# Rework of the fp32 matmuls as three-term float32r split products, with shared SBUF and PSUM tags, DRAM spill of hidden activations and down weights, and a Silu activation

A Trainium2 kernel in Tile, reviewed for correctness before it was run.

## The reference

~~~python
import numpy as np
import jax
import jax.numpy as jnp
def _softmax(x, axis=-1):
    return jax.nn.softmax(x, axis=axis)
def _gelu(x):
    return jax.nn.gelu(x, approximate=True)
def _silu(x):
    return jax.nn.silu(x)
def _sigmoid(x):
    return jax.nn.sigmoid(x)
def _layernorm(x, axis=-1, eps=1e-05):
    m = jnp.mean(x, axis=axis, keepdims=True)
    v = jnp.var(x, axis=axis, keepdims=True)
    return (x - m) / jnp.sqrt(v + eps)
def _scatter_add(tgt, idx, src, axis=0):
    return tgt.at[idx].add(src)
def _segment_sum(src, seg, n):
    return jax.ops.segment_sum(src, seg, n)
kernel_name = 'mk_prb_d1_jaxref_r8_c7faed'
def setup_inputs(seed: int=0):
    np.random.seed(seed)
    _w = jnp.asarray
    def _L0_attn_setup():
        import jax, jax.numpy as jnp
        import numpy as np
        N_STATE = 64
        SEQ_L = 512
        BATCH, HCH = (16, 64)
        DT_MIN, DT_MAX = (0.001, 0.1)
        def _make_DPLR_HiPPO(N):
            P = np.sqrt(1 + 2 * np.arange(N))
            A = P[:, None] * P[None, :]
            A = np.tril(A) - np.diag(np.arange(N))
            nhippo = -A
            p = 0.5 * np.sqrt(2 * np.arange(1, N + 1) + 1.0)
            q = 2 * p
            S = nhippo + p[:, None] * q[None, :]
            Lambda, V = np.linalg.eig(S)
            Vc = V.conj().T
            p_t = Vc @ p
            q_t = Vc @ q.conj()
            return (Lambda, p_t, q_t, Vc)
        def _ri(z):
            return np.stack([z.real, z.imag], axis=-1).astype(np.float32)
        def _cplx(x_ri):
            return x_ri[..., 0] + 1j * x_ri[..., 1]
        def _s4_kernel(Lambda, p, q, B, Ct, step, L):
            Omega = jnp.exp(-2j * jnp.pi * (jnp.arange(L) / L))
            g = 2.0 / step * ((1.0 - Omega) / (1.0 + Omega))
            c = 2.0 / (1.0 + Omega)
            denom = g[:, None] - Lambda[None, :]
            cauchy = lambda v: (v[None, :] / denom).sum(-1)
            k00 = cauchy(Ct.conj() * B)
            k01 = cauchy(Ct.conj() * p)
            k10 = cauchy(q.conj() * B)
            k11 = cauchy(q.conj() * p)
            at_roots = c * (k00 - k01 * (1.0 / (1.0 + k11)) * k10)
            return jnp.fft.ifft(at_roots, L).real
        key = jax.random.key(seed)
        k_u, k_ct, k_b, k_d, k_ls = jax.random.split(key, 5)
        Lambda, p, q, Vc = _make_DPLR_HiPPO(N_STATE)
        u = jax.random.normal(k_u, (BATCH, HCH, SEQ_L), dtype=jnp.float32)
        Ct_ri = jax.random.normal(k_ct, (1, N_STATE, 2), dtype=jnp.float32) / np.sqrt(N_STATE)
        Bp = jax.random.normal(k_b, (N_STATE, 1), dtype=jnp.float32) / np.sqrt(N_STATE)
        D = jax.random.uniform(k_d, (1,), dtype=jnp.float32)
        log_step = jax.random.uniform(k_ls, (1,), dtype=jnp.float32, minval=np.log(DT_MIN), maxval=np.log(DT_MAX))
        return {'u': u, 'Lambda_ri': jnp.asarray(_ri(Lambda)), 'p_ri': jnp.asarray(_ri(p)), 'q_ri': jnp.asarray(_ri(q)), 'Vc_ri': jnp.asarray(_ri(Vc)), 'Ct_ri': Ct_ri, 'Bp': Bp, 'D': D, 'log_step': log_step}
    _L0_attn_in = _L0_attn_setup()
    def _L0_ffn_setup():
        import jax, jax.numpy as jnp
        import numpy as np
        BLOCK = 64
        NF4_CODE = jnp.array([-1.0, -0.6961928009986877, -0.5250730514526367, -0.39491748809814453, -0.28444138169288635, -0.18477343022823334, -0.09105003625154495, 0.0, 0.07958029955625534, 0.16093020141124725, 0.24611230194568634, 0.33791524171829224, 0.44070982933044434, 0.5626170039176941, 0.7229568362236023, 1.0], dtype=jnp.float32)
        def dequant_nf4(q, absmax, shape):
            w = NF4_CODE[q.reshape(-1)]
            w = w.reshape(-1, BLOCK) * absmax[:, None]
            return w.reshape(shape)
        key = jax.random.key(seed)
        ks = jax.random.split(key, 7)
        HD, M = (512, 1792)
        nblk = HD * M // BLOCK
        x = jax.random.normal(ks[0], (2, 256, HD), dtype=jnp.float32)
        gate_q = jax.random.randint(ks[1], (M, HD), 0, 16, dtype=jnp.int32)
        up_q = jax.random.randint(ks[2], (M, HD), 0, 16, dtype=jnp.int32)
        down_q = jax.random.randint(ks[3], (HD, M), 0, 16, dtype=jnp.int32)
        gate_absmax = jax.random.uniform(ks[4], (nblk,), dtype=jnp.float32) * 0.05
        up_absmax = jax.random.uniform(ks[5], (nblk,), dtype=jnp.float32) * 0.05
        down_absmax = jax.random.uniform(ks[6], (nblk,), dtype=jnp.float32) * 0.05
        return {'x': x, 'gate_q': gate_q, 'gate_absmax': gate_absmax, 'up_q': up_q, 'up_absmax': up_absmax, 'down_q': down_q, 'down_absmax': down_absmax}
    _L0_ffn_in = _L0_ffn_setup()
    _d = {'L0_attn_u': _L0_attn_in['u'], 'L0_attn_Lambda_ri': _L0_attn_in['Lambda_ri'], 'L0_attn_p_ri': _L0_attn_in['p_ri'], 'L0_attn_q_ri': _L0_attn_in['q_ri'], 'L0_attn_Vc_ri': _L0_attn_in['Vc_ri'], 'L0_attn_Ct_ri': _L0_attn_in['Ct_ri'], 'L0_attn_Bp': _L0_attn_in['Bp'], 'L0_attn_D': _L0_attn_in['D'], 'L0_attn_log_step': _L0_attn_in['log_step'], 'L0_ffn_gate_q': _L0_ffn_in['gate_q'], 'L0_ffn_gate_absmax': _L0_ffn_in['gate_absmax'], 'L0_ffn_up_q': _L0_ffn_in['up_q'], 'L0_ffn_up_absmax': _L0_ffn_in['up_absmax'], 'L0_ffn_down_q': _L0_ffn_in['down_q'], 'L0_ffn_down_absmax': _L0_ffn_in['down_absmax']}
    _x0 = _d['L0_attn_u']
    _d['L0_attn_u'] = jax.random.normal(jax.random.fold_in(jax.random.key(seed), 1), (4, 512, 512), dtype=_x0.dtype)
    del _x0
    return _d
def reference(L0_attn_u, L0_attn_Lambda_ri, L0_attn_p_ri, L0_attn_q_ri, L0_attn_Vc_ri, L0_attn_Ct_ri, L0_attn_Bp, L0_attn_D, L0_attn_log_step, L0_ffn_gate_q, L0_ffn_gate_absmax, L0_ffn_up_q, L0_ffn_up_absmax, L0_ffn_down_q, L0_ffn_down_absmax):
    def _L0_attn_ref(u, Lambda_ri, p_ri, q_ri, Vc_ri, Ct_ri, Bp, D, log_step):
        import jax, jax.numpy as jnp
        import numpy as np
        N_STATE = 64
        SEQ_L = 512
        BATCH, HCH = (16, 64)
        DT_MIN, DT_MAX = (0.001, 0.1)
        def _make_DPLR_HiPPO(N):
            P = np.sqrt(1 + 2 * np.arange(N))
            A = P[:, None] * P[None, :]
            A = np.tril(A) - np.diag(np.arange(N))
            nhippo = -A
            p = 0.5 * np.sqrt(2 * np.arange(1, N + 1) + 1.0)
            q = 2 * p
            S = nhippo + p[:, None] * q[None, :]
            Lambda, V = np.linalg.eig(S)
            Vc = V.conj().T
            p_t = Vc @ p
            q_t = Vc @ q.conj()
            return (Lambda, p_t, q_t, Vc)
        def _ri(z):
            return np.stack([z.real, z.imag], axis=-1).astype(np.float32)
        def _cplx(x_ri):
            return x_ri[..., 0] + 1j * x_ri[..., 1]
        def _s4_kernel(Lambda, p, q, B, Ct, step, L):
            Omega = jnp.exp(-2j * jnp.pi * (jnp.arange(L) / L))
            g = 2.0 / step * ((1.0 - Omega) / (1.0 + Omega))
            c = 2.0 / (1.0 + Omega)
            denom = g[:, None] - Lambda[None, :]
            cauchy = lambda v: (v[None, :] / denom).sum(-1)
            k00 = cauchy(Ct.conj() * B)
            k01 = cauchy(Ct.conj() * p)
            k10 = cauchy(q.conj() * B)
            k11 = cauchy(q.conj() * p)
            at_roots = c * (k00 - k01 * (1.0 / (1.0 + k11)) * k10)
            return jnp.fft.ifft(at_roots, L).real
        L = u.shape[-1]
        Lambda = _cplx(Lambda_ri)
        p = _cplx(p_ri)
        q = _cplx(q_ri)
        Vc = _cplx(Vc_ri)
        Ct = _cplx(Ct_ri).reshape(-1)
        B = (Vc @ Bp.astype(Vc.dtype)).reshape(-1)
        step = jnp.exp(log_step)[0]
        K = _s4_kernel(Lambda, p, q, B, Ct, step, L).astype(u.dtype)
        n = 2 * L
        y = jnp.fft.irfft(jnp.fft.rfft(u, n=n) * jnp.fft.rfft(K, n=n), n=n)[..., :L]
        return y + D[0] * u
    def _L0_ffn_ref(x, gate_q, gate_absmax, up_q, up_absmax, down_q, down_absmax):
        import jax, jax.numpy as jnp
        import numpy as np
        BLOCK = 64
        NF4_CODE = jnp.array([-1.0, -0.6961928009986877, -0.5250730514526367, -0.39491748809814453, -0.28444138169288635, -0.18477343022823334, -0.09105003625154495, 0.0, 0.07958029955625534, 0.16093020141124725, 0.24611230194568634, 0.33791524171829224, 0.44070982933044434, 0.5626170039176941, 0.7229568362236023, 1.0], dtype=jnp.float32)
        def dequant_nf4(q, absmax, shape):
            w = NF4_CODE[q.reshape(-1)]
            w = w.reshape(-1, BLOCK) * absmax[:, None]
            return w.reshape(shape)
        HD = x.shape[-1]
        M = gate_q.shape[0]
        Wg = dequant_nf4(gate_q, gate_absmax, (M, HD))
        Wu = dequant_nf4(up_q, up_absmax, (M, HD))
        Wd = dequant_nf4(down_q, down_absmax, (HD, M))
        g = jnp.einsum('bsh,mh->bsm', x, Wg)
        u = jnp.einsum('bsh,mh->bsm', x, Wu)
        h = jax.nn.silu(g) * u
        return jnp.einsum('bsm,hm->bsh', h, Wd)
    x = L0_attn_u
    xn = _layernorm(x, axis=-1)
    x = x + _L0_attn_ref(xn, L0_attn_Lambda_ri, L0_attn_p_ri, L0_attn_q_ri, L0_attn_Vc_ri, L0_attn_Ct_ri, L0_attn_Bp, L0_attn_D, L0_attn_log_step) + _L0_ffn_ref(xn, L0_ffn_gate_q, L0_ffn_gate_absmax, L0_ffn_up_q, L0_ffn_up_absmax, L0_ffn_down_q, L0_ffn_down_absmax)
    return x
_drawn_inputs = setup_inputs
def setup_inputs(seed=0):
    import zlib
    import numpy as np
    out = dict(_drawn_inputs(seed))
    spreads = {}
    factors = {'L0_attn_Lambda_ri': 8.0,
     'L0_attn_p_ri': 8.0,
     'L0_attn_q_ri': 8.0,
     'L0_attn_Vc_ri': 8.0,
     'L0_attn_Ct_ri': 8.0,
     'L0_attn_Bp': 8.0,
     'L0_ffn_gate_absmax': 3.802,
     'L0_ffn_up_absmax': 3.832,
     'L0_ffn_down_absmax': 3.833}
    for name, (base, spread) in spreads.items():
        noise = np.random.default_rng([zlib.crc32(name.encode()), seed]).standard_normal(out[name].shape)
        drawn = base * np.exp(spread * noise) if base else spread * noise
        out[name] = jnp.asarray(drawn.astype(out[name].dtype))
    for name, factor in factors.items():
        out[name] = (out[name] * factor).astype(out[name].dtype)
    return out
~~~

## The kernel before

This version passed the check below.

~~~python
from contextlib import ExitStack
import concourse.bass as bass
import concourse.tile as tile
from concourse import mybir
from concourse.masks import make_identity
from concourse._compat import with_exitstack
F32 = mybir.dt.float32
I32 = mybir.dt.int32
AF = mybir.ActivationFunctionType
ALU = mybir.AluOpType
AX = mybir.AxisListType
PSUM = bass.MemoryType.PSUM
P = 128
NTOK = 2048
HD = 512
M = 1792
NS = 64
L = 512
NTB = NTOK // 512
NTT = NTOK // P
NMT = M // P
NC = HD // P
GROUPS = ((0, 1, 2, 3, 4), (5, 6, 7, 8, 9), (10, 11, 12, 13))
EPS = 1e-5
NF4_CODE = (
    -1.0, -0.6961928009986877, -0.5250730514526367, -0.39491748809814453,
    -0.28444138169288635, -0.18477343022823334, -0.09105003625154495, 0.0,
    0.07958029955625534, 0.16093020141124725, 0.24611230194568634, 0.33791524171829224,
    0.44070982933044434, 0.5626170039176941, 0.7229568362236023, 1.0,
)
CHORDS = (
    (0.30380722880363464, 1.1266505718231201), (0.1301555633544922, 0.12570476531982422),
    (0.09966795146465302, 0.014562472701072693), (0.09105003625154495, 0.0),
    (0.08134990185499191, -0.0017696022987365723), (0.0918029397726059, -0.029296517372131348),
    (0.12190717458724976, -0.16882604360580444), (0.2770431637763977, -1.2163453102111816),
)
LOG2E = 1.4426950408889634
LN2_HI = 0.693359375
LN2_LO = -2.12194440054690583e-4
ROUND = 12582912.0
EXP_C = (1 / 5040, 1 / 720, 1 / 120, 1 / 24, 1 / 6, 0.5, 1.0, 1.0)
@with_exitstack
def layernorm_s4_nf4_glu_kernel(
    ctx: ExitStack,
    tc: tile.TileContext,
    x: bass.AP,
    gate_q: bass.AP,
    up_q: bass.AP,
    down_q: bass.AP,
    gate_s: bass.AP,
    up_s: bass.AP,
    down_s: bass.AP,
    s4_cols: bass.AP,
    s4_row: bass.AP,
    trig: bass.AP,
    cos_col: bass.AP,
    dft: bass.AP,
    twist: bass.AP,
    out: bass.AP,
):
    nc = tc.nc
    V, S, G, T = nc.vector, nc.scalar, nc.gpsimd, nc.tensor
    const = ctx.enter_context(tc.tile_pool(name="const", bufs=1))
    work = ctx.enter_context(tc.tile_pool(name="work", bufs=2))
    ps_t = ctx.enter_context(tc.tile_pool(name="ps_t", bufs=2, space=PSUM))
    ps_gu = ctx.enter_context(tc.tile_pool(name="ps_gu", bufs=2, space=PSUM))
    ps_o = ctx.enter_context(tc.tile_pool(name="ps_o", bufs=2, space=PSUM))
    ident = const.tile([P, P], F32, tag="ident", name="ident")
    make_identity(nc, ident)
    xs = [const.tile([P, HD], F32, tag=f"x{t}", name=f"x{t}") for t in range(NTT)]
    xnT = [const.tile([P, NC, 512], F32, tag=f"xnT{b}", name=f"xnT{b}") for b in range(NTB)]
    def load_x(tb):
        for t in range(4 * tb, 4 * tb + 4):
            nc.sync.dma_start(xs[t], x[bass.ts(t, P), :])
    def norm(tb):
        stats = work.tile([P, 4, 6], F32, tag="stats", name=f"stats{tb}")
        mv = work.tile([P, 4, 2], F32, tag="mv", name=f"mv{tb}")
        for j in range(4):
            V.bn_stats(stats[:, j, :], xs[4 * tb + j])
            V.bn_aggr(mv[:, j, :], stats[:, j, :])
        ve = work.tile([P, 4], F32, tag="ve", name=f"ve{tb}")
        sd = work.tile([P, 4], F32, tag="sd", name=f"sd{tb}")
        r0 = work.tile([P, 4], F32, tag="r0", name=f"r0{tb}")
        nt = work.tile([P, 4], F32, tag="nt", name=f"nt{tb}")
        rstd = work.tile([P, 4], F32, tag="rstd", name=f"rstd{tb}")
        V.tensor_scalar(ve, mv[:, :, 1], EPS, None, ALU.add)
        S.activation(sd, ve, AF.Sqrt)
        V.reciprocal(r0, sd)
        V.tensor_tensor(nt, r0, r0, ALU.mult)
        V.tensor_tensor(nt, nt, ve, ALU.mult)
        V.tensor_scalar(nt, nt, -0.5, 1.5, ALU.mult, ALU.add)
        V.tensor_tensor(rstd, r0, nt, ALU.mult)
        for j in range(4):
            t = 4 * tb + j
            xn = work.tile([P, HD], F32, tag="xn", name=f"xn{t}")
            V.tensor_scalar(
                xn, xs[t], mv[:, j, 0:1], rstd[:, j : j + 1], ALU.subtract, ALU.mult
            )
            pt = ps_t.tile([P, NC, P], F32, tag="pt", name=f"pt{t}")
            for c in range(NC):
                T.transpose(pt[:, c, :], xn[:, bass.ts(c, P)], ident)
            S.copy(xnT[tb][:, :, bass.ts(j, P)], pt)
    def dequant(kind, m):
        src_q, src_s, bufs = {
            "g": (gate_q, gate_s, 2), "u": (up_q, up_s, 2), "d": (down_q, down_s, 6),
        }[kind]
        n = f"{kind}{m}"
        q = work.tile([P, 512], I32, tag="q", name=f"q_{n}", bufs=3)
        sc = work.tile([P, 512], F32, tag="sc", name=f"sc_{n}", bufs=3)
        nc.sync.dma_start(q, src_q[m])
        for h in range(2):
            nc.sync.dma_start(
                sc[bass.ts(h, 64), :],
                src_s[2 * m + h : 2 * m + h + 1, :].to_broadcast([64, 512]),
            )
        q7 = work.tile([P, 512], F32, tag="q7", name=f"q7_{n}", bufs=3)
        S.activation(q7, q, AF.Copy, bias=-7.0)
        v = work.tile([P, 8, 512], F32, tag="big", name=f"v_{n}")
        for j, i in enumerate((4, 3, 5, 2, 6, 1, 7, 0)):
            slope, off = CHORDS[i]
            sign = 1.0 if i > 3 else -1.0
            S.activation(
                v[:, j, :], q7, AF.Relu if j < 2 else AF.Copy,
                scale=sign * slope, bias=sign * off,
            )
        V.tensor_tensor(v[:, 0:4, :], v[:, 0:4, :], v[:, 4:8, :], ALU.max)
        V.tensor_tensor(v[:, 0:2, :], v[:, 0:2, :], v[:, 2:4, :], ALU.max)
        V.tensor_tensor(v[:, 0, :], v[:, 0, :], v[:, 1, :], ALU.subtract)
        w = work.tile([P, 512], F32, tag=f"w{kind}", name=f"w_{n}", bufs=bufs)
        G.tensor_tensor(w, v[:, 0, :], sc, ALU.mult)
        return w
    toep = const.tile([P, L], F32, tag="toep", name="toep")
    row = const.tile([P, 66], F32, tag="row", name="row")
    roots = {}
    def s4_roots():
        small = lambda k, name, dt=F32: const.tile([P, k], dt, tag=name, name=name)
        cols = small(136, "cols")
        ccol = small(4, "ccol")
        a = work.tile([P, 8, 512], F32, tag="big", name="s4a")
        nc.sync.dma_start(cols, s4_cols)
        nc.sync.dma_start(row, s4_row.to_broadcast([P, 66]))
        nc.sync.dma_start(ccol, cos_col)
        for j in range(2):
            nc.sync.dma_start(a[:, j, :], trig[j : j + 1, :].to_broadcast([P, 512]))
        ls = row[:, 65:66]
        k, r, y, step, tinv = (small(1, n) for n in ("e_k", "e_r", "e_y", "step", "tinv"))
        e2 = small(1, "e_2", I32)
        V.tensor_scalar(k, ls, LOG2E, ROUND, ALU.mult, ALU.add)
        V.tensor_scalar(k, k, ROUND, None, ALU.subtract)
        V.scalar_tensor_tensor(r, k, -LN2_HI, ls, ALU.mult, ALU.add)
        V.scalar_tensor_tensor(r, k, -LN2_LO, r, ALU.mult, ALU.add)
        V.tensor_scalar(y, r, EXP_C[0], EXP_C[1], ALU.mult, ALU.add)
        for coef in EXP_C[2:]:
            V.tensor_scalar(y, y, r, coef, ALU.mult, ALU.add)
        V.tensor_scalar(e2, k, 127.0, 8388608.0, ALU.add, ALU.mult)
        V.tensor_tensor(step, y, e2.bitcast(F32), ALU.mult)
        V.reciprocal(tinv, step)
        V.tensor_scalar(tinv, tinv, 2.0, None, ALU.mult)
        vb = const.tile([P, 2, NS], F32, tag="vb", name="vb")
        V.tensor_tensor(
            vb,
            cols[:, 8:136].rearrange("p (k r) -> p r k", r=2),
            row[:, 0:NS].unsqueeze(1).to_broadcast([P, 2, NS]),
            ALU.mult,
        )
        bp = const.tile([P, 2, 2], F32, tag="bp", name="bp")
        V.tensor_reduce(bp[:, 0, :], vb, AX.X, ALU.add)
        V.tensor_copy(bp[:, 1, :], cols[:, 2:4])
        u = const.tile([P, 2, 2, 2], F32, tag="u", name="u")
        for j in range(2):
            p1 = const.tile([P, 2, 2], F32, tag=f"p1{j}", name=f"p1{j}")
            p2 = const.tile([P, 2, 2], F32, tag=f"p2{j}", name=f"p2{j}")
            V.tensor_scalar(p1, bp, cols[:, 4 + 2 * j : 5 + 2 * j], None, ALU.mult)
            V.tensor_scalar(p2, bp, cols[:, 5 + 2 * j : 6 + 2 * j], None, ALU.mult)
            V.tensor_tensor(u[:, j, :, 0], p1[:, :, 0], p2[:, :, 1], ALU.add)
            V.tensor_tensor(u[:, j, :, 1], p1[:, :, 1], p2[:, :, 0], ALU.subtract)
        vv = const.tile([P, 4, 2], F32, tag="vv", name="vv")
        uf = u.rearrange("p a b r -> p (a b) r")
        V.tensor_copy(vv[0:NS], uf[0:NS])
        V.tensor_scalar(vv[NS:P, :, 0], uf[NS:P, :, 1], -1.0, None, ALU.mult)
        V.tensor_copy(vv[NS:P, :, 1], uf[NS:P, :, 0])
        nlam = small(2, "nlam")
        V.tensor_scalar(nlam, cols[:, 0:2], -1.0, None, ALU.mult)
        sn, cs, er, ei, t1, t2, rd, inv = (a[:, j, :] for j in range(8))
        V.tensor_scalar(er, cs, nlam[:, 0:1], None, ALU.mult)
        V.tensor_scalar(t1, sn, tinv, None, ALU.mult)
        V.scalar_tensor_tensor(ei, cs, nlam[:, 1:2], t1, ALU.mult, ALU.add)
        V.tensor_tensor(t2, er, er, ALU.mult)
        V.tensor_tensor(t1, ei, ei, ALU.mult)
        V.tensor_tensor(t2, t2, t1, ALU.add)
        V.reciprocal(rd, t2)
        V.tensor_tensor(inv[0:NS], er[0:NS], rd[0:NS], ALU.mult)
        V.scalar_tensor_tensor(inv[NS:P], ei[NS:P], -1.0, rd[NS:P], ALU.mult, ALU.mult)
        pss = ps_t.tile([P, 4, 8], F32, tag="pt", name="pss")
        for r4 in range(4):
            T.matmul(
                pss[:, r4, :], inv[:, bass.ts(r4, P)], vv.rearrange("p j r -> p (j r)"),
                start=True, stop=True,
            )
        ss = const.tile([P, 4, 8], F32, tag="ss", name="ss")
        V.tensor_copy(ss, pss)
        f = lambda i: ss[:, :, i]
        s00r, s00i, s01r, s01i, s10r, s10i, s11r, s11i = (f(i) for i in range(8))
        dr, di, nr, ni, w1, w2, rr, zr, zi, qr, qi, nqi = (
            small(4, n)
            for n in ("dr", "di", "nr", "ni", "w1", "w2", "rr", "zr", "zi", "qr", "qi", "nqi")
        )
        mul = lambda o, i0, i1: V.tensor_tensor(o, i0, i1, ALU.mult)
        add = lambda o, i0, i1: V.tensor_tensor(o, i0, i1, ALU.add)
        sub = lambda o, i0, i1: V.tensor_tensor(o, i0, i1, ALU.subtract)
        mul(dr, s11r, ccol)
        V.tensor_scalar(dr, dr, 1.0, None, ALU.add)
        mul(di, s11i, ccol)
        mul(nr, s01r, s10r)
        mul(w1, s01i, s10i)
        sub(nr, nr, w1)
        mul(ni, s01r, s10i)
        mul(w2, s01i, s10r)
        add(ni, ni, w2)
        mul(w1, dr, dr)
        mul(w2, di, di)
        add(rr, w1, w2)
        V.reciprocal(rr, rr)
        mul(rr, rr, ccol)
        mul(zr, nr, dr)
        mul(w1, ni, di)
        add(zr, zr, w1)
        mul(zr, zr, rr)
        mul(zi, ni, dr)
        mul(w2, nr, di)
        sub(zi, zi, w2)
        mul(zi, zi, rr)
        sub(qr, s00r, zr)
        sub(qi, s00i, zi)
        V.tensor_scalar(nqi, qi, -1.0, None, ALU.mult)
        roots.update(qr=qr, qi=qi, nqi=nqi)
    def s4_toeplitz():
        qr, qi, nqi = roots["qr"], roots["qi"], roots["nqi"]
        b = work.tile([P, 8, 512], F32, tag="big", name="s4b")
        nc.sync.dma_start(b[:, 0:4, 0:256], dft)
        nc.sync.dma_start(b[:, 4:6, :], twist)
        G.tensor_scalar(b[:, 0:4, 256:512], b[:, 0:4, 0:256], -1.0, None, ALU.mult)
        al, be, ar, ai = (b[:, j, :] for j in range(4, 8))
        for r4 in range(4):
            c = bass.ts(r4, P)
            o = slice(r4, r4 + 1)
            V.tensor_scalar(ar[:, c], al[:, c], qr[:, o], None, ALU.mult)
            V.scalar_tensor_tensor(ar[:, c], be[:, c], nqi[:, o], ar[:, c], ALU.mult, ALU.add)
            V.tensor_scalar(ai[:, c], al[:, c], qi[:, o], None, ALU.mult)
            V.scalar_tensor_tensor(ai[:, c], be[:, c], qr[:, o], ai[:, c], ALU.mult, ALU.add)
        pm = ps_t.tile([P, L], F32, tag="pt", name="pm")
        for jb in range(4):
            for r4 in range(4):
                for part, lhsT in enumerate((ar, ai)):
                    T.matmul(
                        pm[:, bass.ts(jb, P)],
                        lhsT[:, bass.ts(r4, P)],
                        b[:, r4, bass.ts((r4 * jb + part) % 4, P)],
                        start=(r4 == 0 and part == 0),
                        stop=(r4 == 3 and part == 1),
                    )
        V.tensor_copy(toep, pm)
        G.affine_select(
            out=toep[:, 0:P], in_=toep[:, 0:P], pattern=[[1, P]], compare_op=ALU.is_ge,
            fill=0.0, base=0, channel_multiplier=-1,
        )
        V.scalar_tensor_tensor(
            toep[:, 0:P], ident, row[:, 64:65], toep[:, 0:P], ALU.mult, ALU.add
        )
    def hidden(m, wg, wu):
        h = work.tile([P, NTOK], F32, tag="h", name=f"h{m}", bufs=6)
        for tb in range(NTB):
            if m == 0 and tb > 0:
                norm(tb)
            pg = ps_gu.tile([P, 512], F32, tag="pg", name=f"pg{m}_{tb}")
            pu = ps_gu.tile([P, 512], F32, tag="pu", name=f"pu{m}_{tb}")
            for ps, w in ((pg, wg), (pu, wu)):
                for c in range(NC):
                    T.matmul(
                        ps, w[:, bass.ts(c, P)], xnT[tb][:, c, :],
                        start=(c == 0), stop=(c == NC - 1),
                    )
            sg = work.tile([P, 512], F32, tag="sg", name=f"sg{m}_{tb}")
            S.activation(sg, pg, AF.Sigmoid)
            gs = work.tile([P, 512], F32, tag="gs", name=f"gs{m}_{tb}")
            V.tensor_tensor(gs, pg, sg, ALU.mult)
            V.tensor_tensor(h[:, bass.ts(tb, 512)], pu, gs, ALU.mult)
        return h
    def down(group, hs, wd):
        first, last = group is GROUPS[0], group is GROUPS[-1]
        for t in range(NTT):
            po = ps_o.tile([P, HD], F32, tag="po", name=f"po{group[0]}_{t}")
            if first:
                for i in range(NC):
                    T.matmul(
                        po[:, i * P : HD],
                        xnT[t // 4][:, i, bass.ts(t % 4, P)],
                        toep[:, 0 : HD - i * P],
                        start=(i == 0), stop=False,
                    )
            for m in group:
                T.matmul(
                    po, hs[m][:, bass.ts(t, P)], wd[m],
                    start=(not first and m == group[0]), stop=(m == group[-1]),
                )
            V.tensor_tensor(xs[t], xs[t], po, ALU.add)
            if last:
                nc.sync.dma_start(out[bass.ts(t, P), :], xs[t])
    load_x(0)
    wg, wu, wd, hs = {}, {}, {}, {}
    norm(0)
    wg[0], wu[0] = dequant("g", 0), dequant("u", 0)
    for tb in range(1, NTB):
        load_x(tb)
    for group in GROUPS:
        for m in group:
            if m + 1 < NMT:
                wg[m + 1], wu[m + 1] = dequant("g", m + 1), dequant("u", m + 1)
            hs[m] = hidden(m, wg[m], wu[m])
            wd[m] = dequant("d", m)
            if m == 1:
                s4_roots()
            if m == 2:
                s4_toeplitz()
        down(group, hs, wd)
def _layouts(a):
    import numpy as np
    def gu_q(q):
        return np.asarray(q).reshape(NMT, P, NC, P).transpose(0, 3, 2, 1).reshape(NMT, P, 512)
    def gu_s(s):
        return (
            np.asarray(s).reshape(NMT, P, NC, 2).transpose(0, 3, 2, 1).reshape(2 * NMT, 512)
        )
    lam, p, q, vc, ct = (
        np.asarray(a[f"L0_attn_{n}_ri"]) for n in ("Lambda", "p", "q", "Vc", "Ct")
    )
    state = np.concatenate(
        [lam, p, ct.reshape(NS, 2), q, vc.reshape(NS, 2 * NS)], axis=1
    )
    row = [np.asarray(a[f"L0_attn_{n}"]).reshape(-1) for n in ("Bp", "D", "log_step")]
    lr = 4 * np.arange(P)[:, None] + np.arange(4)[None, :]
    half = np.pi * lr / L
    th = 2 * np.pi * ((lr[:, :, None] * np.arange(P)) % L) / L
    tw = np.pi * ((lr[:, :, None] * (1 - 2 * np.arange(P))) % (2 * L)) / L
    f = np.float32
    return {
        "x": np.asarray(a["L0_attn_u"]).reshape(NTOK, HD),
        "gate_q": gu_q(a["L0_ffn_gate_q"]),
        "up_q": gu_q(a["L0_ffn_up_q"]),
        "down_q": np.asarray(a["L0_ffn_down_q"]).reshape(HD, NMT, P).transpose(1, 2, 0),
        "gate_s": gu_s(a["L0_ffn_gate_absmax"]),
        "up_s": gu_s(a["L0_ffn_up_absmax"]),
        "down_s": np.asarray(a["L0_ffn_down_absmax"]).reshape(HD, 2 * NMT).transpose(1, 0),
        "s4_cols": np.tile(state, (2, 1)),
        "s4_row": np.concatenate(row)[None, :],
        "trig": np.stack([np.sin(half), np.cos(half)]).transpose(0, 2, 1).reshape(2, L).astype(f),
        "cos_col": np.cos(half).astype(f),
        "dft": np.concatenate([np.cos(th), -np.sin(th)], axis=2).astype(f),
        "twist": (np.stack([np.cos(tw), np.sin(tw)], axis=1) / L).reshape(P, 2, 512).astype(f),
    }
def kernel(**inputs):
    import numpy as np
    import concourse.bacc as bacc
    from concourse.bass_utils import run_bass_kernel_spmd as run
    nc = bacc.Bacc("TRN2", target_bir_lowering=False, num_devices=1)
    arrays, args = {}, []
    for name, v in _layouts(inputs).items():
        v = np.ascontiguousarray(v)
        arrays[f"in_{name}_dram"] = v
        args.append(
            nc.dram_tensor(
                f"in_{name}_dram", v.shape, mybir.dt.from_np(v.dtype), kind="ExternalInput"
            ).ap()
        )
    args.append(nc.dram_tensor("out_dram", (NTOK, HD), F32, kind="ExternalOutput").ap())
    with tile.TileContext(nc) as tc:
        layernorm_s4_nf4_glu_kernel(tc, *args)
    r = run(nc, [arrays], core_ids=[0])
    return r.results[0]["out_dram"].reshape(4, 512, HD)
~~~

## The change

The rewrite replaces slow fp32 matmuls with float32r ones while keeping close to fp32 accuracy. Each operand is split into a high and a low part plus a difference, and three products are recombined as `(LAM + 1) * r1 - r2`. To make room, hidden activations, dequantised down weights and the residual go through DRAM tiles. All PSUM use shares one pool of four two-bank tiles, and the down projection runs last, one token block at a time.

~~~diff
--- before.py
+++ after.py
@@ -5,8 +5,9 @@
 from concourse.masks import make_identity
 from concourse._compat import with_exitstack
 F32 = mybir.dt.float32
 I32 = mybir.dt.int32
+F32R = mybir.dt.float32r
 AF = mybir.ActivationFunctionType
 ALU = mybir.AluOpType
 AX = mybir.AxisListType
 PSUM = bass.MemoryType.PSUM
@@ -19,9 +20,9 @@
 NTB = NTOK // 512
 NTT = NTOK // P
 NMT = M // P
 NC = HD // P
-GROUPS = ((0, 1, 2, 3, 4), (5, 6, 7, 8, 9), (10, 11, 12, 13))
+CHUNKS = ((0, 1, 2, 3), (4, 5, 6), (7, 8, 9), (10, 11, 12, 13))
 EPS = 1e-5
 NF4_CODE = (
     -1.0, -0.6961928009986877, -0.5250730514526367, -0.39491748809814453,
     -0.28444138169288635, -0.18477343022823334, -0.09105003625154495, 0.0,
@@ -33,8 +34,10 @@
     (0.09966795146465302, 0.014562472701072693), (0.09105003625154495, 0.0),
     (0.08134990185499191, -0.0017696022987365723), (0.0918029397726059, -0.029296517372131348),
     (0.12190717458724976, -0.16882604360580444), (0.2770431637763977, -1.2163453102111816),
 )
+TRIM = 1.0 - 2.0 ** -13
+LAM = 4096.0
 LOG2E = 1.4426950408889634
 LN2_HI = 0.693359375
 LN2_LO = -2.12194440054690583e-4
 ROUND = 12582912.0
@@ -61,17 +64,22 @@
     nc = tc.nc
     V, S, G, T = nc.vector, nc.scalar, nc.gpsimd, nc.tensor
     const = ctx.enter_context(tc.tile_pool(name="const", bufs=1))
     work = ctx.enter_context(tc.tile_pool(name="work", bufs=2))
-    ps_t = ctx.enter_context(tc.tile_pool(name="ps_t", bufs=2, space=PSUM))
-    ps_gu = ctx.enter_context(tc.tile_pool(name="ps_gu", bufs=2, space=PSUM))
-    ps_o = ctx.enter_context(tc.tile_pool(name="ps_o", bufs=2, space=PSUM))
+    psum = ctx.enter_context(tc.tile_pool(name="psum", bufs=4, space=PSUM))
+    def bank2(name):
+        return psum.tile([P, 2, 512], F32, tag="ps", name=name)
+    f = lambda ap: ap.bitcast(F32)
+    h_dram = [[tc.dram_tile([P, 512], F32, name=f"hd{m}_{b}") for b in range(NTB)] for m in range(NMT)]
+    wd_dram = [tc.dram_tile([P, 3, 512], F32, name=f"wdd{m}") for m in range(NMT)]
+    res_dram = [tc.dram_tile([P, HD], F32, name=f"rd{t}") for t in range(NTT)]
     ident = const.tile([P, P], F32, tag="ident", name="ident")
     make_identity(nc, ident)
-    xs = [const.tile([P, HD], F32, tag=f"x{t}", name=f"x{t}") for t in range(NTT)]
-    xnT = [const.tile([P, NC, 512], F32, tag=f"xnT{b}", name=f"xnT{b}") for b in range(NTB)]
+    xs = {}
+    xT = []
     def load_x(tb):
         for t in range(4 * tb, 4 * tb + 4):
+            xs[t] = work.tile([P, HD], F32, tag="xt", name=f"x{t}", bufs=4)
             nc.sync.dma_start(xs[t], x[bass.ts(t, P), :])
     def norm(tb):
         stats = work.tile([P, 4, 6], F32, tag="stats", name=f"stats{tb}")
         mv = work.tile([P, 4, 2], F32, tag="mv", name=f"mv{tb}")
@@ -89,60 +97,73 @@
         V.tensor_tensor(nt, r0, r0, ALU.mult)
         V.tensor_tensor(nt, nt, ve, ALU.mult)
         V.tensor_scalar(nt, nt, -0.5, 1.5, ALU.mult, ALU.add)
         V.tensor_tensor(rstd, r0, nt, ALU.mult)
-        for j in range(4):
-            t = 4 * tb + j
-            xn = work.tile([P, HD], F32, tag="xn", name=f"xn{t}")
-            V.tensor_scalar(
-                xn, xs[t], mv[:, j, 0:1], rstd[:, j : j + 1], ALU.subtract, ALU.mult
-            )
-            pt = ps_t.tile([P, NC, P], F32, tag="pt", name=f"pt{t}")
-            for c in range(NC):
-                T.transpose(pt[:, c, :], xn[:, bass.ts(c, P)], ident)
-            S.copy(xnT[tb][:, :, bass.ts(j, P)], pt)
+        xh, xl, xd = (
+            work.tile([P, NC, 512], F32R, tag="xp", name=f"x{k}T{tb}", bufs=12) for k in "hld"
+        )
+        xT.append((xh, xl, xd))
+        for jj in range(2):
+            pt = bank2(f"pt{tb}_{jj}")
+            for i in range(2):
+                j = 2 * jj + i
+                t = 4 * tb + j
+                xn = work.tile([P, HD], F32, tag="tk", name=f"xn{t}", bufs=4)
+                V.tensor_scalar(
+                    xn, xs[t], mv[:, j, 0:1], rstd[:, j : j + 1], ALU.subtract, ALU.mult
+                )
+                for c in range(NC):
+                    T.transpose(pt[:, i, bass.ts(c, P)], xn[:, bass.ts(c, P)], ident)
+                o = (slice(None), slice(None), bass.ts(j, P))
+                pc = pt[:, i, :].rearrange("p (c q) -> p c q", c=NC)
+                S.activation(xh[o], pc, AF.Copy, scale=TRIM)
+                V.tensor_tensor(xl[o], pc, f(xh[o]), ALU.subtract)
+        V.scalar_tensor_tensor(xd, f(xl), -LAM, f(xh), ALU.mult, ALU.add)
     def dequant(kind, m):
-        src_q, src_s, bufs = {
-            "g": (gate_q, gate_s, 2), "u": (up_q, up_s, 2), "d": (down_q, down_s, 6),
-        }[kind]
+        src_q, src_s = {"g": (gate_q, gate_s), "u": (up_q, up_s), "d": (down_q, down_s)}[kind]
         n = f"{kind}{m}"
-        q = work.tile([P, 512], I32, tag="q", name=f"q_{n}", bufs=3)
-        sc = work.tile([P, 512], F32, tag="sc", name=f"sc_{n}", bufs=3)
+        q = work.tile([P, 512], I32, tag="q", name=f"q_{n}")
+        sc = work.tile([P, 512], F32, tag="sc", name=f"sc_{n}")
         nc.sync.dma_start(q, src_q[m])
         for h in range(2):
             nc.sync.dma_start(
                 sc[bass.ts(h, 64), :],
                 src_s[2 * m + h : 2 * m + h + 1, :].to_broadcast([64, 512]),
             )
-        q7 = work.tile([P, 512], F32, tag="q7", name=f"q7_{n}", bufs=3)
+        q7 = work.tile([P, 512], F32, tag="q7", name=f"q7_{n}")
         S.activation(q7, q, AF.Copy, bias=-7.0)
-        v = work.tile([P, 8, 512], F32, tag="big", name=f"v_{n}")
+        va, vb = (work.tile([P, 4, 512], F32, tag="v", name=f"v{k}_{n}", bufs=3) for k in "ab")
         for j, i in enumerate((4, 3, 5, 2, 6, 1, 7, 0)):
             slope, off = CHORDS[i]
             sign = 1.0 if i > 3 else -1.0
             S.activation(
-                v[:, j, :], q7, AF.Relu if j < 2 else AF.Copy,
+                (va, vb)[j // 4][:, j % 4, :], q7, AF.Relu if j < 2 else AF.Copy,
                 scale=sign * slope, bias=sign * off,
             )
-        V.tensor_tensor(v[:, 0:4, :], v[:, 0:4, :], v[:, 4:8, :], ALU.max)
-        V.tensor_tensor(v[:, 0:2, :], v[:, 0:2, :], v[:, 2:4, :], ALU.max)
-        V.tensor_tensor(v[:, 0, :], v[:, 0, :], v[:, 1, :], ALU.subtract)
-        w = work.tile([P, 512], F32, tag=f"w{kind}", name=f"w_{n}", bufs=bufs)
-        G.tensor_tensor(w, v[:, 0, :], sc, ALU.mult)
-        return w
-    toep = const.tile([P, L], F32, tag="toep", name="toep")
+        V.tensor_tensor(va, va, vb, ALU.max)
+        V.tensor_tensor(va[:, 0:2, :], va[:, 0:2, :], va[:, 2:4, :], ALU.max)
+        V.tensor_tensor(va[:, 0, :], va[:, 0, :], va[:, 1, :], ALU.subtract)
+        w = work.tile([P, 512], F32, tag="w", name=f"w_{n}")
+        G.tensor_tensor(w, va[:, 0, :], sc, ALU.mult)
+        return split_w(w, n)
+    def split_w(w, n):
+        wp = work.tile([P, 3, 512], F32R, tag="wp", name=f"wp_{n}", bufs=5)
+        S.activation(wp[:, 0, :], w, AF.Copy, scale=TRIM / LAM)
+        V.scalar_tensor_tensor(wp[:, 1, :], f(wp[:, 0, :]), -LAM, w, ALU.mult, ALU.add)
+        G.tensor_tensor(wp[:, 2, :], f(wp[:, 0, :]), f(wp[:, 1, :]), ALU.subtract)
+        return wp
     row = const.tile([P, 66], F32, tag="row", name="row")
     roots = {}
     def s4_roots():
         small = lambda k, name, dt=F32: const.tile([P, k], dt, tag=name, name=name)
         cols = small(136, "cols")
         ccol = small(4, "ccol")
-        a = work.tile([P, 8, 512], F32, tag="big", name="s4a")
+        a0, a1 = (work.tile([P, 4, 512], F32, tag="v", name=f"s4a{k}", bufs=3) for k in range(2))
         nc.sync.dma_start(cols, s4_cols)
         nc.sync.dma_start(row, s4_row.to_broadcast([P, 66]))
         nc.sync.dma_start(ccol, cos_col)
         for j in range(2):
-            nc.sync.dma_start(a[:, j, :], trig[j : j + 1, :].to_broadcast([P, 512]))
+            nc.sync.dma_start(a0[:, j, :], trig[j : j + 1, :].to_broadcast([P, 512]))
         ls = row[:, 65:66]
         k, r, y, step, tinv = (small(1, n) for n in ("e_k", "e_r", "e_y", "step", "tinv"))
         e2 = small(1, "e_2", I32)
         V.tensor_scalar(k, ls, LOG2E, ROUND, ALU.mult, ALU.add)
@@ -180,9 +201,9 @@
         V.tensor_scalar(vv[NS:P, :, 0], uf[NS:P, :, 1], -1.0, None, ALU.mult)
         V.tensor_copy(vv[NS:P, :, 1], uf[NS:P, :, 0])
         nlam = small(2, "nlam")
         V.tensor_scalar(nlam, cols[:, 0:2], -1.0, None, ALU.mult)
-        sn, cs, er, ei, t1, t2, rd, inv = (a[:, j, :] for j in range(8))
+        sn, cs, er, ei, t1, t2, rd, inv = (a[:, j, :] for a in (a0, a1) for j in range(4))
         V.tensor_scalar(er, cs, nlam[:, 0:1], None, ALU.mult)
         V.tensor_scalar(t1, sn, tinv, None, ALU.mult)
         V.scalar_tensor_tensor(ei, cs, nlam[:, 1:2], t1, ALU.mult, ALU.add)
         V.tensor_tensor(t2, er, er, ALU.mult)
@@ -190,18 +211,17 @@
         V.tensor_tensor(t2, t2, t1, ALU.add)
         V.reciprocal(rd, t2)
         V.tensor_tensor(inv[0:NS], er[0:NS], rd[0:NS], ALU.mult)
         V.scalar_tensor_tensor(inv[NS:P], ei[NS:P], -1.0, rd[NS:P], ALU.mult, ALU.mult)
-        pss = ps_t.tile([P, 4, 8], F32, tag="pt", name="pss")
+        pss = bank2("pss")[:, 0, 0:32].rearrange("p (r k) -> p r k", r=4)
         for r4 in range(4):
             T.matmul(
                 pss[:, r4, :], inv[:, bass.ts(r4, P)], vv.rearrange("p j r -> p (j r)"),
                 start=True, stop=True,
             )
         ss = const.tile([P, 4, 8], F32, tag="ss", name="ss")
         V.tensor_copy(ss, pss)
-        f = lambda i: ss[:, :, i]
-        s00r, s00i, s01r, s01i, s10r, s10i, s11r, s11i = (f(i) for i in range(8))
+        s00r, s00i, s01r, s01i, s10r, s10i, s11r, s11i = (ss[:, :, i] for i in range(8))
         dr, di, nr, ni, w1, w2, rr, zr, zi, qr, qi, nqi = (
             small(4, n)
             for n in ("dr", "di", "nr", "ni", "w1", "w2", "rr", "zr", "zi", "qr", "qi", "nqi")
         )
@@ -235,21 +255,21 @@
         V.tensor_scalar(nqi, qi, -1.0, None, ALU.mult)
         roots.update(qr=qr, qi=qi, nqi=nqi)
     def s4_toeplitz():
         qr, qi, nqi = roots["qr"], roots["qi"], roots["nqi"]
-        b = work.tile([P, 8, 512], F32, tag="big", name="s4b")
+        b, b1 = (work.tile([P, 4, 512], F32, tag="v", name=f"s4b{k}", bufs=3) for k in range(2))
         nc.sync.dma_start(b[:, 0:4, 0:256], dft)
-        nc.sync.dma_start(b[:, 4:6, :], twist)
+        nc.sync.dma_start(b1[:, 0:2, :], twist)
         G.tensor_scalar(b[:, 0:4, 256:512], b[:, 0:4, 0:256], -1.0, None, ALU.mult)
-        al, be, ar, ai = (b[:, j, :] for j in range(4, 8))
+        al, be, ar, ai = (b1[:, j, :] for j in range(4))
         for r4 in range(4):
             c = bass.ts(r4, P)
             o = slice(r4, r4 + 1)
             V.tensor_scalar(ar[:, c], al[:, c], qr[:, o], None, ALU.mult)
             V.scalar_tensor_tensor(ar[:, c], be[:, c], nqi[:, o], ar[:, c], ALU.mult, ALU.add)
             V.tensor_scalar(ai[:, c], al[:, c], qi[:, o], None, ALU.mult)
             V.scalar_tensor_tensor(ai[:, c], be[:, c], qr[:, o], ai[:, c], ALU.mult, ALU.add)
-        pm = ps_t.tile([P, L], F32, tag="pt", name="pm")
+        pm = bank2("pm")[:, 0, :]
         for jb in range(4):
             for r4 in range(4):
                 for part, lhsT in enumerate((ar, ai)):
                     T.matmul(
@@ -258,72 +278,119 @@
                         b[:, r4, bass.ts((r4 * jb + part) % 4, P)],
                         start=(r4 == 0 and part == 0),
                         stop=(r4 == 3 and part == 1),
                     )
+        toep = work.tile([P, L], F32, tag="w", name="toep")
         V.tensor_copy(toep, pm)
         G.affine_select(
             out=toep[:, 0:P], in_=toep[:, 0:P], pattern=[[1, P]], compare_op=ALU.is_ge,
             fill=0.0, base=0, channel_multiplier=-1,
         )
         V.scalar_tensor_tensor(
             toep[:, 0:P], ident, row[:, 64:65], toep[:, 0:P], ALU.mult, ALU.add
         )
+        return split_w(toep, "toep")
     def hidden(m, wg, wu):
-        h = work.tile([P, NTOK], F32, tag="h", name=f"h{m}", bufs=6)
         for tb in range(NTB):
             if m == 0 and tb > 0:
+                load_x(tb)
                 norm(tb)
-            pg = ps_gu.tile([P, 512], F32, tag="pg", name=f"pg{m}_{tb}")
-            pu = ps_gu.tile([P, 512], F32, tag="pu", name=f"pu{m}_{tb}")
-            for ps, w in ((pg, wg), (pu, wu)):
-                for c in range(NC):
-                    T.matmul(
-                        ps, w[:, bass.ts(c, P)], xnT[tb][:, c, :],
-                        start=(c == 0), stop=(c == NC - 1),
-                    )
+            xh, xl, xd = xT[tb]
+            r2, r1 = bank2(f"r2_{m}_{tb}"), bank2(f"r1_{m}_{tb}")
+            for o, terms in ((r2, ((2, xd),)), (r1, ((0, xh), (1, xl)))):
+                for k, w in enumerate((wg, wu)):
+                    for c in range(NC):
+                        for i, (part, xp) in enumerate(terms):
+                            T.matmul(
+                                o[:, k, :], w[:, part, bass.ts(c, P)], xp[:, c, :],
+                                start=(c == 0 and i == 0),
+                                stop=(c == NC - 1 and i == len(terms) - 1),
+                            )
+            c2 = work.tile([P, 2, 512], F32, tag="c2", name=f"c2_{m}_{tb}")
+            S.copy(c2, r2)
+            gu = work.tile([P, 2, 512], F32, tag="gu", name=f"gu{m}_{tb}")
+            V.scalar_tensor_tensor(gu, r1, LAM + 1.0, c2, ALU.mult, ALU.subtract)
             sg = work.tile([P, 512], F32, tag="sg", name=f"sg{m}_{tb}")
-            S.activation(sg, pg, AF.Sigmoid)
-            gs = work.tile([P, 512], F32, tag="gs", name=f"gs{m}_{tb}")
-            V.tensor_tensor(gs, pg, sg, ALU.mult)
-            V.tensor_tensor(h[:, bass.ts(tb, 512)], pu, gs, ALU.mult)
-        return h
-    def down(group, hs, wd):
-        first, last = group is GROUPS[0], group is GROUPS[-1]
-        for t in range(NTT):
-            po = ps_o.tile([P, HD], F32, tag="po", name=f"po{group[0]}_{t}")
-            if first:
+            S.activation(sg, gu[:, 0, :], AF.Silu)
+            h = work.tile([P, 512], F32, tag="tk", name=f"h{m}_{tb}", bufs=4)
+            V.tensor_tensor(h, gu[:, 1, :], sg, ALU.mult)
+            nc.sync.dma_start(h_dram[m][tb], h)
+    def conv(tb, toep):
+        xh, xl, xd = xT[tb]
+        for j in range(4):
+            t = 4 * tb + j
+            xr = work.tile([P, HD], F32, tag="xt", name=f"xr{t}", bufs=4)
+            nc.sync.dma_start(xr, x[bass.ts(t, P), :])
+            po = bank2(f"pc{t}")
+            for k, terms in ((1, ((2, xd),)), (0, ((0, xh), (1, xl)))):
                 for i in range(NC):
-                    T.matmul(
-                        po[:, i * P : HD],
-                        xnT[t // 4][:, i, bass.ts(t % 4, P)],
-                        toep[:, 0 : HD - i * P],
-                        start=(i == 0), stop=False,
-                    )
-            for m in group:
-                T.matmul(
-                    po, hs[m][:, bass.ts(t, P)], wd[m],
-                    start=(not first and m == group[0]), stop=(m == group[-1]),
+                    for n, (part, xp) in enumerate(terms):
+                        T.matmul(
+                            po[:, k, i * P : HD], xp[:, i, bass.ts(j, P)],
+                            toep[:, part, 0 : HD - i * P],
+                            start=(i == 0 and n == 0),
+                            stop=(i == NC - 1 and n == len(terms) - 1),
+                        )
+            join(po, xr, f"{t}")
+            nc.sync.dma_start(res_dram[t], xr)
+    def join(po, xr, n):
+        c2 = work.tile([P, HD], F32, tag="c2", name=f"cc{n}")
+        S.copy(c2, po[:, 1, :])
+        G.tensor_tensor(c2, xr, c2, ALU.subtract)
+        V.scalar_tensor_tensor(xr, po[:, 0, :], LAM + 1.0, c2, ALU.mult, ALU.add)
+    def down(tb, wd):
+        po = [bank2(f"po{4 * tb + j}") for j in range(4)]
+        for chunk in CHUNKS:
+            hp = {}
+            for m in chunk:
+                h = work.tile([P, 512], F32, tag="tk", name=f"hl{m}_{tb}", bufs=4)
+                nc.sync.dma_start(h, h_dram[m][tb])
+                hp[m] = work.tile([P, 3, 512], F32R, tag="wp", name=f"hp{m}_{tb}", bufs=5)
+                S.activation(hp[m][:, 0, :], h, AF.Copy, scale=TRIM)
+                G.tensor_tensor(hp[m][:, 1, :], h, f(hp[m][:, 0, :]), ALU.subtract)
+                V.scalar_tensor_tensor(
+                    hp[m][:, 2, :], f(hp[m][:, 1, :]), -LAM, f(hp[m][:, 0, :]), ALU.mult, ALU.add
                 )
-            V.tensor_tensor(xs[t], xs[t], po, ALU.add)
-            if last:
-                nc.sync.dma_start(out[bass.ts(t, P), :], xs[t])
+            for j in range(4):
+                for m in chunk:
+                    first, last = m == 0, m == NMT - 1
+                    for part in range(3):
+                        T.matmul(
+                            po[j][:, part // 2, :], hp[m][:, part, bass.ts(j, P)], wd(m, part),
+                            start=(first and part != 1), stop=(last and part != 0),
+                        )
+        for j in range(4):
+            t = 4 * tb + j
+            xr = work.tile([P, HD], F32, tag="xt", name=f"xo{t}", bufs=4)
+            nc.sync.dma_start(xr, res_dram[t])
+            join(po[j], xr, f"o{t}")
+            nc.sync.dma_start(out[bass.ts(t, P), :], xr)
     load_x(0)
-    wg, wu, wd, hs = {}, {}, {}, {}
+    wg, wu = {}, {}
     norm(0)
     wg[0], wu[0] = dequant("g", 0), dequant("u", 0)
-    for tb in range(1, NTB):
-        load_x(tb)
-    for group in GROUPS:
-        for m in group:
-            if m + 1 < NMT:
-                wg[m + 1], wu[m + 1] = dequant("g", m + 1), dequant("u", m + 1)
-            hs[m] = hidden(m, wg[m], wu[m])
-            wd[m] = dequant("d", m)
-            if m == 1:
-                s4_roots()
-            if m == 2:
-                s4_toeplitz()
-        down(group, hs, wd)
+    for m in range(NMT):
+        if m + 1 < NMT:
+            wg[m + 1], wu[m + 1] = dequant("g", m + 1), dequant("u", m + 1)
+        hidden(m, wg[m], wu[m])
+        nc.sync.dma_start(wd_dram[m], f(dequant("d", m)))
+        if m == 1:
+            s4_roots()
+        if m == 2:
+            toep = s4_toeplitz()
+        if 3 <= m < 7:
+            conv(m - 3, toep)
+    wdt = []
+    for i in range((3 * NMT + 3) // 4):
+        wt = work.tile([P, NC, 512], F32R, tag="xp", name=f"wdt{i}", bufs=12)
+        for k in range(4):
+            m, part = divmod(4 * i + k, 3)
+            if m < NMT:
+                nc.sync.dma_start(f(wt[:, k, :]), wd_dram[m][:, part, :])
+        wdt.append(wt)
+    wd = lambda m, part: wdt[(3 * m + part) // 4][:, (3 * m + part) % 4, :]
+    for tb in range(NTB):
+        down(tb, wd)
 def _layouts(a):
     import numpy as np
     def gu_q(q):
         return np.asarray(q).reshape(NMT, P, NC, P).transpose(0, 3, 2, 1).reshape(NMT, P, 512)
~~~

## The check

The check is the build for the chip, then a run in the instruction-level simulator with its race detector on. The run must end, and the outputs must be finite and agree with the reference within bounds. The ways it can end:

A. it passes
B. a data race: two accesses to the same memory (SBUF, PSUM or DRAM) that nothing orders, a PSUM bank conflict among them
C. a semaphore race: a wait that different increments can meet, or an increment or clear that is not ordered with a wait and can change what the wait sees
D. deadlock or hang: instructions wait on each other for ever, whether the build finds the cycle, the simulator stops, or the run times out
E. NaN or inf turns up in an output or on the way
F. wrong values: finite, but they differ from the reference by more than the check allows
G. a read of memory that was never written or still holds another tile's data, or an access out of bounds
H. the build refuses the kernel: no space, an operand or instruction that the hardware rules do not allow, or a check of the builder such as low-precision accumulation
I. the chip stops the program with an error

## The review, before the run

**Algebra.** Write w = 4096a + b and x = xh + xl. `r1` holds a·xh + b·xl, and `r2` holds (a−b)(xh − 4096·xl). Then 4097·r1 − r2 = (4096a + b)(xh + xl), the full product.
- `conv` and `down` use the same pairing. In `down`, `part // 2` sends parts 0 and 1 to bank 0 and part 2 to bank 1.
- `join` forms xr + 4097·po0 − po1, which is correct.
- `r2` is about 1/4096 of the result, so a 12-bit rounding of its operands costs about 2^-24. If float32r writes do not round and the matmul is full fp32, the identity still holds.
- `TRIM`, `TRIM / LAM` and 4097 are exact in fp32.

**PSUM.** Four tiles of two banks fill all 8 banks. Each `[:, k, :]` slice is exactly one 2 KiB bank.
- In `down`, `start=(first and part != 1)` starts bank 0 and bank 1 once each. `stop=(last and part != 0)` closes both.
- In `conv`, the i=0 matmul writes all 512 columns with start, and later ones add on a suffix. Nothing unwritten is read.
- No two open groups share a bank. Each vector instruction reads only one PSUM operand, because `S.copy(c2, r2)` evacuates the other.

**Slots, walked in program order.**
- `xp` (12): four blocks of xh, xl and xd use all 12 until `hidden(13)`. Then come 45 // 4 = 11 `wdt` tiles.
- `wp` (5): the peak is at m=3, with g3, u3, toep, g4 and u4, exactly 5. `d3` comes after `hidden(3)` frees two. In `down` at most 4 `hp` tiles are live.
- `v` (3): two live per dequant or S4 stage. `w` (2): one live.
- `tk` (4) and `xt` (4): the peak is the four x tiles of one `load_x`, which die in `norm` before the next load.
- `ps` (4): `down` holds four and releases them at `join`.

Sequential execution always finds a slot, and first writes per tag follow code order, so no slot cycle exists.

**SBUF space.** The work pool comes to 207,424 bytes per partition (xp 98,304, wp 30,720, v 24,576 and the rest). The const pool is about 2,850, for a total near 210,300. The SBUF page of the Trainium skill gives about 208 KiB usable, which is 212,992. It fits with about 2.7 KB to spare.

**DRAM traffic.** `h_dram`, `wd_dram` and `res_dram` tiles are each written whole once and read later. They come from `tc.dram_tile`, so ordering depends on Tile tracking them like other tiles. The second read of `x` is of an unmodified input.

**Indices.** `wd(13, 2)` is flat index 41, which is tile 10, slot 1, and it is written. Slots 2 and 3 of the last `wdt` are unwritten and never read. `xd` is computed after all four j slices of `xh` and `xl`. `conv(m - 3)` for m = 3..6 covers the four blocks after `toep` exists.

**Carried-over maths.** Dequant's max tree gives the same result with `va` and `vb`. The S4 code keeps its eight scratch rows across two tiles. `pss` and `pm` keep their shapes inside a bank.

**Operand rules.** Engines write F32R tiles and read them back through `f(...)` as F32.
- The `wdt` loads go through an F32 view, `nc.sync.dma_start(f(wt[:, k, :]), ...)`. The skill's DMA page says a float32r destination always casts and casting needs GpSimd, so the view is needed on the sync queue. The bytes were already rounded when `split_w` wrote them.
- A builder rule that every producer of a float32r matmul operand must itself write float32r would reject this.

**Silu.** `AF.Silu` replaces Sigmoid plus a multiply. It is a listed function, and its argument `gu[:, 0, :]` is fully written.

**Least trusted place.** The `wdt` reload, written as F32 and consumed as F32R, followed by `tc.dram_tile` and Silu support. No line shown makes any of these fail.

Chances: A 0.64, B 0.03, C 0.01, D 0.04, E 0.02, F 0.07, G 0.03, H 0.14, I 0.02.

Forecast: A.

## The result

The version passed the check. It also gave the right result on a Trainium2 chip.

## An earlier try

An earlier version of this change deadlocked:

~~~text
DeadlockException: Deadlock detected!
Tile x12_294 (needed by I-295, InstDMACopy from kernel.py::82) is waiting for a slot of tag 'tk' of pool 'work' (bufs=8); all of that tag's slots are held by x10_290, x11_292, x4_278, x5_280, x6_282, x7_284, x8_286, x9_288.
Tile wp_u2_749 (needed by I-750, InstActivation from kernel.py::150) is waiting for a slot of tag 'wp' of pool 'work' (bufs=5); all of that tag's slots are held by wp_g0_248, wp_g1_324, wp_g2_723, wp_u0_274, wp_u1_350.
Tile sc_d2_1220 (needed by I-1222, InstDMACopy from kernel.py::128) is waiting for a slot of tag 'sc' of pool 'work' (bufs=2); all of that tag's slots are held by sc_g3_1028, sc_u3_1054.
Tile q7_g4_1313 (needed by I-1314, InstActivation from kernel.py::133) is waiting for a slot of tag 'q7' of pool 'work' (bufs=2); all of that tag's slots are held by q7_d2_1224, q7_u3_1058.
Tile q_d3_1500 (needed by I-1502, InstDMACopy from kernel.py::126) is waiting for a slot of tag 'q' of pool 'work' (bufs=2); all of that tag's slots are held by q_g4_1308, q_u4_1334.
[cut]
~~~

From that version to this one:

~~~diff
--- before.py
+++ after.py
@@ -78,7 +78,7 @@
     xT = []
     def load_x(tb):
         for t in range(4 * tb, 4 * tb + 4):
-            xs[t] = work.tile([P, HD], F32, tag="tk", name=f"x{t}", bufs=8)
+            xs[t] = work.tile([P, HD], F32, tag="xt", name=f"x{t}", bufs=4)
             nc.sync.dma_start(xs[t], x[bass.ts(t, P), :])
     def norm(tb):
         stats = work.tile([P, 4, 6], F32, tag="stats", name=f"stats{tb}")
@@ -107,7 +107,7 @@
             for i in range(2):
                 j = 2 * jj + i
                 t = 4 * tb + j
-                xn = work.tile([P, HD], F32, tag="tk", name=f"xn{t}", bufs=8)
+                xn = work.tile([P, HD], F32, tag="tk", name=f"xn{t}", bufs=4)
                 V.tensor_scalar(
                     xn, xs[t], mv[:, j, 0:1], rstd[:, j : j + 1], ALU.subtract, ALU.mult
                 )
@@ -292,6 +292,7 @@
     def hidden(m, wg, wu):
         for tb in range(NTB):
             if m == 0 and tb > 0:
+                load_x(tb)
                 norm(tb)
             xh, xl, xd = xT[tb]
             r2, r1 = bank2(f"r2_{m}_{tb}"), bank2(f"r1_{m}_{tb}")
@@ -310,14 +311,14 @@
             V.scalar_tensor_tensor(gu, r1, LAM + 1.0, c2, ALU.mult, ALU.subtract)
             sg = work.tile([P, 512], F32, tag="sg", name=f"sg{m}_{tb}")
             S.activation(sg, gu[:, 0, :], AF.Silu)
-            h = work.tile([P, 512], F32, tag="tk", name=f"h{m}_{tb}", bufs=8)
+            h = work.tile([P, 512], F32, tag="tk", name=f"h{m}_{tb}", bufs=4)
             V.tensor_tensor(h, gu[:, 1, :], sg, ALU.mult)
             nc.sync.dma_start(h_dram[m][tb], h)
     def conv(tb, toep):
         xh, xl, xd = xT[tb]
         for j in range(4):
             t = 4 * tb + j
-            xr = work.tile([P, HD], F32, tag="tk", name=f"xr{t}", bufs=8)
+            xr = work.tile([P, HD], F32, tag="xt", name=f"xr{t}", bufs=4)
             nc.sync.dma_start(xr, x[bass.ts(t, P), :])
             po = bank2(f"pc{t}")
             for k, terms in ((1, ((2, xd),)), (0, ((0, xh), (1, xl)))):
@@ -341,7 +342,7 @@
         for chunk in CHUNKS:
             hp = {}
             for m in chunk:
-                h = work.tile([P, 512], F32, tag="tk", name=f"hl{m}_{tb}", bufs=8)
+                h = work.tile([P, 512], F32, tag="tk", name=f"hl{m}_{tb}", bufs=4)
                 nc.sync.dma_start(h, h_dram[m][tb])
                 hp[m] = work.tile([P, 3, 512], F32R, tag="wp", name=f"hp{m}_{tb}", bufs=5)
                 S.activation(hp[m][:, 0, :], h, AF.Copy, scale=TRIM)
@@ -359,7 +360,7 @@
                         )
         for j in range(4):
             t = 4 * tb + j
-            xr = work.tile([P, HD], F32, tag="tk", name=f"xo{t}", bufs=8)
+            xr = work.tile([P, HD], F32, tag="xt", name=f"xo{t}", bufs=4)
             nc.sync.dma_start(xr, res_dram[t])
             join(po[j], xr, f"o{t}")
             nc.sync.dma_start(out[bass.ts(t, P), :], xr)
@@ -367,8 +368,6 @@
     wg, wu = {}, {}
     norm(0)
     wg[0], wu[0] = dequant("g", 0), dequant("u", 0)
-    for tb in range(1, NTB):
-        load_x(tb)
     for m in range(NMT):
         if m + 1 < NMT:
             wg[m + 1], wu[m + 1] = dequant("g", m + 1), dequant("u", m + 1)
~~~

## Why

**Slots of `tk` and `xt`.** The earlier try decides here. It kept `x`, `xn`, `h`, `hl`, `xr` and `xo` in one tag `tk` with `bufs=8`, and loaded blocks 1 to 3 before the `m` loop.

In code order, after `x0` to `x3` and `xn0` to `xn3` of block 0, `x4` to `x11` (from `load_x(1)` and `load_x(2)`) come next. Then come `x12` to `x15` (from `load_x(3)`), `h0_0`, and `xn4` in `norm(1)`. The message shows the waiter `x12` with all eight slots held by `x4` to `x11`.

Those holders are last read when `xn` is written in `norm(1)` and `norm(2)`. `xn4` has the same tag and a later first write, so it cannot take a slot before `x12`. So `x12` waits for `x4` to be released, and `x4` waits on an instruction that is queued behind `x12`.

The `wp_u2` wait follows from this. `wp_g0` and `wp_u0` are released only by `hidden(0)`, whose blocks 1 to 3 need the norms that never run.

This version moves `x`, with `xr` and `xo`, to a second tag, `tag="xt", ... bufs=4`, and calls `load_x(tb)` just before `norm(tb)`. `x4` now needs the slot of `x0`, whose readers all lie in `norm(0)`, earlier in code. `tk` then rotates `xn`, `h` and `hl`, and each is read soon after its write. The slot count is unchanged at 4 + 4 = 8; only the order and the sharing changed. Whether the tag split or the moved load would have been enough alone was not run.

**`wp`, five slots.** At the dequants of m = 3 to 6 the live tiles are the two current weights, the two next ones and `toep`, exactly five. `d` tiles are stored to `wd_dram` and released. A smaller count was not run.

**PSUM groups in `down`.** The sum in each `po` runs over 14 values of `m`. `start=(first and part != 1)` opens bank 0 with part 0 and bank 1 with part 2. The PSUM page of the Trainium skill says a matmul with the start flag clears the bank's bits and overwrites. A start on part 1 as well would therefore lose the part 0 product of `m == 0` (not run). The next block's `po` tiles wait for `join`, which is earlier in code.

**One PSUM operand per vector instruction.** `S.copy(c2, r2)` moves one product out before `V.scalar_tensor_tensor(gu, r1, LAM + 1.0, c2, ...)` reads the other. `join` does the same.

**Numbers.** With w = 4096a + b and x = xh + xl, 4097(a·xh + b·xl) − (a − b)(xh − 4096xl) equals w·x. The low parts are computed from the stored high parts, as in `V.tensor_tensor(xl[o], pc, f(xh[o]), ALU.subtract)`, so a rounding in the high part is carried into the low part. Computing `xl` from an unrounded high part would break that (not run).

**DRAM spill.** Each `h_dram`, `wd_dram` and `res_dram` tile is written once and read later. No explicit wait appears in the kernel, so the order is Tile's. The race detector accepted it.

**`float32r` reload.** `nc.sync.dma_start(f(wt[:, k, :]), ...)` uses an F32 view, and the build accepted F32-loaded bytes as F32R matmul operands. The form without `f` was not run.

**Not settled.** The margin to the error bound is not shown, nor how many bits float32r keeps, nor whether `TRIM` is needed.

## On a chip

The simulator pass alone leaves open how the chip rounds float32r operands and how accurate its Silu is; this version also gave the right result on a Trainium2 chip. No error figure is printed for that run, and nothing shown gives the float32r width, so the margin stays unknown.

## The review in hindsight

The forecast was right. The deciding step was the slot walk: "Sequential execution always finds a slot, and first writes per tag follow code order, so no slot cycle exists." The earlier try fails exactly this test, because `x12` to `x15` were to be written before the readers of `x4` to `x11`.

One gap lies in the line on the two four-slot tags. "`tk` (4) and `xt` (4): the peak is the four x tiles of one `load_x`" describes only `xt`. The rotation of `xn`, `h` and `hl` through `tk` was not written out, although it holds by the same argument.

The place named as least trusted, the `wdt` reload with `tc.dram_tile` and Silu, turned out sound. The doubt about a rule on float32r producers was answered only by the build.

## What to carry to other kernels

When several kinds of tile share one tag, list their first writes in code order. For each tile that must wait, check that the last readers of some holder do not need a later tile of the same tag. Loading ahead of use is the risky case: eight slots deadlocked with the loads up front, while four plus four in separate tags, loaded just before use, built and ran. When a sum is spread over several matmuls and banks, no two open sums share a bank, and the banks are not memset to 0 first, check that each bank gets exactly one start per sum, on the sum's first matmul issued into it.
